# A change to a kernel

A Trainium2 kernel in raw Bass. Each change is traced through the code before it is run; then its result is given, and at the end why.

## The inputs

From the reference program:

~~~python
kernel_name = 'mk_seq_postln_d1_jaxref_r4_5f8911'
~~~

The reference program's inputs, by name, type and shape:

~~~text
L0_attn_x: float32 [4, 1024, 256]
L0_attn_Wq: float32 [256, 256]
L0_attn_bq: float32 [256]
L0_attn_Wdown: float32 [256, 64]
L0_attn_bdown: float32 [64]
L0_attn_Wup: float32 [64, 512]
L0_attn_bup: float32 [512]
L0_attn_Wout: float32 [256, 256]
L0_attn_bout: float32 [256]
L0_ffn_Wg: float32 [8, 256]
L0_ffn_W1: float32 [8, 1024, 256]
L0_ffn_b1: float32 [8, 1024]
L0_ffn_Wo: float32 [256, 512]
L0_ffn_bo: float32 [256]
~~~

## The kernel

This version passes the check below. Parts that the changes do not touch are left out, as marked.

~~~python
from contextlib import ExitStack
import numpy as np
import concourse.bass as bass
from concourse import mybir
F32 = mybir.dt.float32
BF16 = mybir.dt.bfloat16
U32 = mybir.dt.uint32
I32 = mybir.dt.int32
ALU = mybir.AluOpType
ACT = mybir.ActivationFunctionType
AX = mybir.AxisListType
# ... lines 12 to 17 stand in the diff
E, HID = 8, 512
TOPK = 2
T = N // P
GT = 4
NG = T // GT
U = 2 * GT
BR = P
CAP = N + BR
NB = N * TOPK // BR + E - 1
# ... lines 27 to 32 stand in the diff
    return {
        "eye": np.eye(P, dtype=np.float32),
        "before": np.triu(np.ones((P, P), np.float32), 1),
# ... lines 36 to 41 stand in the diff
    return ap.broadcast_to(shape)
def postln_kernel(nc, d, out):
    with ExitStack() as ctx:
        def sb(name, shape, dt=F32):
            return ctx.enter_context(nc.sbuf_tensor(name, shape, dt))
        def psum(name, shape):
# ... lines 48 to 56 stand in the diff
        before_b = sb("before_b", [P, P], BF16)
        ones_b = sb("ones_b", [P, P], BF16)
        iota8 = sb("iota8", [P, E])
        base8 = sb("base8", [P, E])
# ... lines 61 to 64 left out
        bq_split = sb("bq_split", [P, D + E], BF16)
        wout = sb("wout", [P, NC, D + E])
        by_split = sb("by_split", [P, D + E], BF16)
        wg = sb("wg", [P, NC, E])
# ... lines 69 to 78 stand in the diff
        def sb1(name, shape, dt=F32):
            return stage1.enter_context(nc.sbuf_tensor(name, shape, dt))
# ... lines 81 to 87 stand in the diff
        lx = sb1("lx", [P, U, E])
        sprod = sb1("sprod", [P, 2, DH, HG])
        smax = sb1("smax", [P, H])
        sdiff = sb1("sdiff", [P, 2, HG])
# ... lines 92 to 96 left out
        res = sb1("res", [P, 2, D])
# ... lines 98 to 101 left out
        mean_shift = sb1("mean_shift", [P, U])
# ... lines 103 to 116 left out
        pos_sel = sb1("pos_sel", [P, GT, TOPK, E])
        posi = sb1("posi", [P, 2, GT, TOPK], U32)
        count = sb("count", [P, E])
        count_i = sb("count_i", [P, E], I32)
# ... lines 121 to 127 stand in the diff
        expert_raw = sb("expert_raw", [P, 1])
# ... lines 129 to 132 left out
        iota_p = sb("iota_p", [P, 1])
        warm = sb("warm", [P, 1])
# ... lines 135 to 152 stand in the diff
        b1 = sprod_all.rearrange("p (e n) -> p e n", e=E)
# ... lines 154 to 163 stand in the diff
        ps_kv = psum("ps_kv", [P, 512])
# ... lines 165 to 179 left out
        topf = ps_o[:, 392:400].rearrange("p (t s) -> p t s", s=TOPK)
        posf = ps_o[:, 412:420].rearrange("p (t s) -> p t s", s=TOPK)
# ... lines 182 to 194 left out
        q_ready, kv_ready = sem("q_ready"), sem("kv_ready")
# ... lines 196 to 202 left out
        vprod_ready = sem("vprod_ready")
# ... lines 204 to 246 stand in the diff
        def after_waits(eng):
            eng.sem_inc(waits_met, 1)
        def slots(eng, slot):
# ... lines 250 to 255 stand in the diff
            return t, (j - lag) % U, steady or 0 <= t < T, (lambda k: steady or t >= k)
        def weight_chunks(m, j, steady):
            if j % GT == GT - 1:
                g, first = m * 2 + j // GT, 0
            elif j % GT == 0:
                g, first = m * 2 + j // GT - 1, 2
            else:
                return []
            return [(g, first), (g, first + 1)] if steady or 0 <= g < E else []
        def rounds(m, j, lag):
            return m * 2 + (j - lag - 2) // GT + 1
# ... lines 267 to 276 stand in the diff
                    slot(m, j, False)
        def block_of(m, j, lag, steady):
            t = m * 3 + (j - lag)
            return t, (j - lag) % 3, steady or 0 <= t < NB, (lambda k: steady or t >= k)
        def late_tile(m, j, lag, steady):
            t = m * U + (j - lag)
            return t, (j - lag) % U, steady or 0 <= t < T, (lambda k: steady or t >= k)
# ... lines 284 to 294 stand in the diff
            for name, buf in (("wdown", wdown), ("bdown", bdown), ("wup", wup)):
                sp.dma_start(buf[:], d[name]).then_inc(w_in, 16)
            sp.dma_start(xt[:, 1], d["xT"][1]).then_inc(xt_in[1], 16)
            sp.dma_start(eye[:], d["eye"]).then_inc(consts_in, 16)
            for t in range(2, GT):
                sp.dma_start(xt[:, t], d["xT"][t]).then_inc(xt_in[t], 16)
# ... lines 301 to 306 stand in the diff
                if live:
                    if past(GT):
                        sp.wait_ge(ln_step, LN * (t - GT) + 1)
                    sp.dma_start(xtok[:, jt % GT], d["x"][t]).then_inc(x_in[jt % GT], 16)
                t, jt, live, past = tile_of(m, j, -2, steady)
# ... lines 312 to 358 stand in the diff
        @block.tensor
        def _(pe):
            def setup_gate():
# ... lines 362 to 368 left out
                for c in range(NC):
                    mm = pe.matmul(ps_r[:, 3 * E:4 * E], bout_cols[:, c], wg[:, c], start=(c == 0), stop=(c == NC - 1))
                mm.then_inc(gate_mm, 1)
# ... lines 372 to 376 left out
            def slot(m, j, steady):
# ... lines 378 to 380 left out
                if live:
# ... lines 382 to 385 left out
                    for k in range(DH):
                        mm = pe.matmul(ps_s[:, 0:HG], eye[:], sprod[:, b, k], start=(k == 0), stop=(k == DH - 1))
# ... lines 388 to 398 left out
                if live:
# ... lines 400 to 402 left out
                    for c in range(NC):
                        mm = pe.matmul(ps_lat, wdown[:, c], xt[:, jt % GT, c], start=(c == 0), stop=(c == NC - 1))
# ... lines 405 to 431 left out
                if live:
# ... lines 433 to 437 left out
                    for k in range(GT):
                        mm = pe.matmul(ps_tot, ones_b[:], member[:, k], start=(k == 0), stop=(k == GT - 1))
# ... lines 440 to 442 left out
            for k in range(2):
                mm = pe.matmul(ps_r[:, k * P:(k + 1) * P], ones[:], diag[:, k], start=True, stop=True)
# ... lines 445 to 449 left out
            def block_slot(m, j, steady):
                b, jb, live, past = block_of(m, j, 2, steady)
# ... lines 452 to 461 left out
                b, jb, live, past = block_of(m, j, 3, steady)
                if live:
                    e = pe.value_load(tab_expert[0:1, bass.ds(b, 1)], min_val=0, max_val=E - 1)
                    pe.wait_ge(xt_copied, b + 1)
                    if past(3):
                        pe.wait_ge(g_ready, b - 2)
                    for half in (1, 0):
                        n = 0
                        for w, x in ((w1_hi, 0), (w1_hi, 1), (w1_lo, 0)):
                            for kc in range(NC):
                                at = kc * 2 * HID + half * HID
                                mm = pe.matmul(hidden_bank[jb][half][:], xts[:, jb, x, kc],
# ... lines 474 to 476 left out
                        mm.then_inc(hidden_ready, 1)
            block_slots(pe, block_slot)
            def late_slot(m, j, steady):
                t, jt, live, past = late_tile(m, j, 1, steady)
# ... lines 481 to 499 stand in the diff
            act.dma_start(xt[:, 0], d["xT"][0]).then_inc(xt_in[0], 16)
            act.dma_start(wq[:], d["wq"]).then_inc(wq_in, 16)
            act.wait_ge(w_in, 16 * WEIGHT_LOADS)
            def slot(m, j, steady):
                if m == T // U and j == 4:
# ... lines 505 to 510 stand in the diff
                    act.activation(gexp[:], gdiff[:], ACT.Exp).then_inc(gexp_ready, 1)
                t, jt, live, past = tile_of(m, j, 3, steady)
                if live:
                    act.wait_ge(ot_ready, t + 1)
                    act.wait_ge(lat_ready, t + 6 if steady else min(t + 6, T))
                    if past(1):
                        act.wait_ge(y_ready, t)
                    act.copy(ot[:].rearrange("p c k -> p (c k)"), ps_t[:, 0:D]).then_inc(ot_copied, 1)
                t, jt, live, past = tile_of(m, j, -2, steady)
                if live:
                    act.wait_ge(lat_ready, t + 1)
                    if past(2):
                        act.wait_ge(kv_ready, t - 1)
                    act.activation(lat[0:LAT, jt % 2], ps_lat[0:LAT], ACT.Identity, bias=bdown[:]).then_inc(lat_copied, 1)
# ... lines 525 to 532 left out
                if live:
# ... lines 534 to 536 left out
                    act.copy(qt[:, jt % 2], ps_q[:, 0:D]).then_inc(q_copied, 1)
                    if past(U):
                        act.wait_ge(lraw_ready, t - U + 1)
                    act.copy(lx[:, jt], ps_q[:, D:D + E]).then_inc(lx_copied, 1)
                    act.wait_ge(kv_ready, t + 1)
                    if past(GT):
                        act.wait_ge(vprod_ready, t - GT + 1)
                    act.copy(kv[:, jt % GT], ps_kv[:]).then_inc(kv_copied, 1)
                t, jt, live, past = tile_of(m, j, 4, steady)
                if live:
                    act.wait_ge(rstd_ready, t + 1)
# ... lines 548 to 562 stand in the diff
                    act.wait_ge(w1_in, 16 * (g + 1))
# ... lines 564 to 570 stand in the diff
            def block_slot(m, j, steady):
                b, jb, live, past = block_of(m, j, 2, steady)
                if live:
                    act.wait_ge(xrow_t, b + 1)
                    if past(3):
                        act.wait_ge(hidden_ready, 2 * (b - 2))
# ... lines 577 to 597 stand in the diff
                if live:
# ... lines 599 to 608 stand in the diff
        def _(pool):
# ... lines 610 to 615 left out
            pool.wait_ge(before_in, 16)
# ... lines 617 to 622 stand in the diff
                    b = jt % 2
                    pool.wait_ge(q_copied, t + 1)
                    pool.wait_ge(kv_copied, t + 1)
                    if past(2):
                        pool.wait_ge(scores_ready, t - 1)
                    qr = qt[:, b].rearrange("p (d h o) -> p d h o", h=H, o=1).broadcast_to([P, DH, H, H])
                    kr = kv[:, jt % GT, 0:D].rearrange("p (d o g) -> p d o g", o=1, g=H).broadcast_to([P, DH, H, H])
                    pool.tensor_tensor(sprod[:, b].rearrange("p d (h g) -> p d h g", h=H), qr, kr,
                                       ALU.mult).then_inc(sprod_ready, 1)
                t, jt, live, past = tile_of(m, j, 4, steady)
                if live:
                    b = jt % 2
                    pool.wait_ge(ln_step, LN * (t + 1))
                    if past(U):
                        pool.wait_ge(x1_ready, t - U + 1)
                        pool.wait_ge(route_step, ROUTE * (m * 2 + (j - 6) // GT - 1))
                    pool.tensor_tensor(rstd[:, jt:jt + 1], veps[:, b:b + 1], mhalf[:], ALU.pow).then_inc(rstd_ready, 1)
                for g, c in weight_chunks(m, j, steady):
                    pool.wait_ge(w1_hi_done, g + 1)
                    pool.tensor_tensor(
                        w1_lo[:, bass.ds(g, 1), c * 512:(c + 1) * 512].rearrange("p o n -> p (o n)"),
# ... lines 644 to 703 stand in the diff
                dve.wait_ge(bias_step, at + 1)
                dve.tensor_tensor(b_rest, row, b_hi, ALU.subtract).then_inc(bias_step, 1)
# ... lines 706 to 709 left out
                dve.tensor_tensor(row, b_rest, b_mid, ALU.subtract).then_inc(bias_step, 1)
# ... lines 711 to 719 stand in the diff
                if not steady and m == 0 and j == 4:
# ... lines 721 to 725 left out
                    dve.tensor_copy(wout[:, :, D:], ps_r[:, 0:NC * E].rearrange("p (c e) -> p c e", e=E)).then_inc(gate_set, 1)
# ... lines 727 to 733 left out
                q, k, routed, _ = group_of(m, j, steady)
# ... lines 735 to 831 left out
                if routed:
# ... lines 833 to 841 left out
                    dve.tensor_tensor(comb[:, bass.ds(q * GT, GT)], top[:, :, 0:TOPK],
                                      vinv.rearrange("p (t o) -> p t o", o=1).broadcast_to([P, GT, TOPK]),
                                      ALU.mult).then_inc(route_step, 1)
                if live2:
                    dve.wait_ge(vprod_ready, t2 + 1)
                    dve.tensor_reduce(osum, vprod[:], AX.X, ALU.add).then_inc(norm_step, 1)
                if routed:
                    dve.wait_ge(count_ready, q + 1)
                    run_b = run[:].rearrange("p (o e) -> p o e", o=1).broadcast_to([P, GT, E])
                    dve.tensor_tensor(pos8, ps_pos, run_b, ALU.add).then_inc(route_step, 1)
                    dve.wait_ge(route_step, at + 25)
                    for s in range(TOPK):
                        ins = dve.tensor_tensor(pos_sel[:, :, s], onehot[:, :, s], pos8, ALU.mult)
                    ins.then_inc(route_step, 1)
                    dve.tensor_tensor(run[:], run[:], ps_tot, ALU.add).then_inc(route_step, 1)
# ... lines 857 to 865 stand in the diff
                        dve.wait_ge(ot_ready, t2 - 1)
                    dve.tensor_tensor(
                        onorm[:, b2].rearrange("p (h d) -> p h d", h=H), osum.rearrange("p (h d) -> p h d", h=H),
# ... lines 869 to 875 stand in the diff
                step += 1
                ins.then_inc(table_step, 1)
                if then:
                    dve.wait_ge(table_step, step)
# ... lines 880 to 891 left out
            table(dve.scalar_tensor_tensor(out=row[:], in0=iota_p[:], scalar=float(BR), in1=row_raw[:],
                                           op0=ALU.mult, op1=ALU.add))
            table(dve.tensor_scalar(diag[:, 1], eye[:], expert[:], None, ALU.mult), then=False)
            table(dve.tensor_scalar(diag[:, 0], eye[:], row[:], None, ALU.mult), then=False)
            dve.wait_ge(tab_mm, 1)
# ... lines 897 to 913 stand in the diff
            dve.wait_ge(b1_in, 16 * E)
            def block_slot(m, j, steady):
                b, jb, live, past = block_of(m, j, 3, steady)
                if live:
                    lin, gate = hidden_bank[jb]
                    e = dve.value_load(tab_expert[0:1, bass.ds(b, 1)], min_val=0, max_val=E - 1)
                    def bias(half):
                        return b1[:, bass.ds(e, 1), half * HID:(half + 1) * HID].rearrange("p o n -> p (o n)")
                    dve.wait_ge(hidden_ready, 2 * b + 1)
                    dve.tensor_tensor(gate[:], gate[:], bias(1), ALU.add).then_inc(gate_biased, 1)
                    dve.wait_ge(hidden_ready, 2 * b + 2)
# ... lines 925 to 961 stand in the diff
                    after_waits(dve)
                    dve.bn_aggr(mv3[:, jt // GT, jt % GT], stats3[:, jt % GT]).then_inc(mv_ready, 1)
                g, k, live, past = late_group(m, j, 5, steady)
                if live:
                    dve.wait_ge(mv_ready, GT * (g + 1))
# ... lines 967 to 978 stand in the diff
    x = g["attn_x"].reshape(T, P, D)
    wup = g["attn_Wup"].reshape(LAT, H, 2, DH).transpose(0, 2, 3, 1).reshape(LAT, 2 * D)
    bup = g["attn_bup"].reshape(H, 2, DH).transpose(1, 2, 0).reshape(2 * D)
# ... lines 982 to 1019 left out
~~~

## The check

Each version is built for the chip and then run in the instruction-level simulator with its race detector on. The run must end, and the outputs must be finite and agree with the reference within bounds. A version can fail by a data race, a semaphore race, a deadlock, NaN or inf, wrong values, a read of memory that it has not written, or a refusal by the build. The simulator fills memory that was never written with NaN and refuses most reads of bytes that still belong to an earlier tile. The race detector takes semaphore waits and drains, with what follows from them, as order. Queue order serves between TensorE's matmuls and transposes, except in the row-tile case below; on another engine it does not order a compute instruction's write after an earlier compute instruction's read, whatever the distance. It also counts as data races, when nothing orders them, two engines on one PSUM bank and 32-partition quadrant, reads included; two matmuls from different row tiles of one tiling mode into one bank and quadrant; and two Pool instructions in which different Q7 cores both read or both write the same 16 partitions, the cores being counted from each operand's start partition. A wait on an engine's compute instruction covers its earlier compute instructions. Most reads of SBUF or PSUM bytes last written under another tensor's name are refused, padding included.

## Change 1, to the kernel above

~~~diff
--- before.py
+++ after.py
@@ -12,6 +12,7 @@
 P = 128
 N, D = 4096, 256
 NC = D // P
+XW = D + 1
 H, DH = 16, 16
 HG = H * H
 LAT = 64
@@ -27,6 +28,8 @@
 ZROW = E * CAP
 USED = N * TOPK // BR
 ROWS = ZROW + (NB - USED) * BR
+PADS = E + NB - USED
+G_ROWS = N * TOPK + PADS * BR
 LN_EPS, GATE_EPS = 1e-5, 1e-9
 QUARTER = DH ** -0.5
 def shape_constants():
@@ -36,6 +39,7 @@
         "ones": np.ones((P, P), np.float32),
         "iota8": np.ascontiguousarray(np.broadcast_to(np.arange(E, dtype=np.float32), (P, E))),
         "base8": np.ascontiguousarray(np.broadcast_to(np.arange(E, dtype=np.float32) * CAP, (P, E))),
+        "ids": np.arange(G_ROWS, dtype=np.uint32).reshape(TOPK * T + PADS, P).T,
         "iota_p": np.arange(P, dtype=np.float32).reshape(P, 1),
     }
 def bc(ap, shape):
@@ -48,9 +52,8 @@
             return ctx.enter_context(nc.psum_tensor(name, shape, F32))
         def sem(name):
             return ctx.enter_context(nc.semaphore(name))
-        routed_x = nc.dram_tensor("routed_x", (ROWS, D), F32, kind="Internal").ap()
-        x1_dram = nc.dram_tensor("x1_dram", (T, P, D), F32, kind="Internal").ap()
-        routed_g = nc.dram_tensor("routed_g", (NB * BR, HID), F32, kind="Internal").ap()
+        routed_x = nc.dram_tensor("routed_x", (ROWS, XW), F32, kind="Internal").ap()
+        routed_g = nc.dram_tensor("routed_g", (G_ROWS, HID), F32, kind="Internal").ap()
         eye = sb("eye", [P, P])
         before = sb("before", [P, P])
         ones = sb("ones_sb", [P, P])
@@ -69,10 +72,8 @@
         w1_hi = sb("w1_hi", [P, E, NC * 2 * HID], BF16)
         w1_lo = sb("w1_lo", [P, E, NC * 2 * HID], BF16)
         comb = sb("comb", [P, T, TOPK])
-        pos_x = sb("pos_x", [P, T, TOPK])
-        choice = sb("choice", [P, T, TOPK])
-        pos = sb("pos", [P, T, TOPK], U32)
-        shift = sb("shift", [P, T * TOPK])
+        x1 = sb("x1", [P, T, XW])
+        ids = sb("ids", [P, TOPK * T + PADS], U32)
         csum = sb("csum", [P, T])
         run = sb("run", [P, E])
         stage1 = ctx.enter_context(ExitStack())
@@ -81,7 +82,6 @@
         w1_raw = sb1("w1_raw", [P, NC * 2 * HID])
         xt = sb1("xt", [P, GT, NC, P])
         xtok = sb1("xtok", [P, GT, D])
-        x1 = sb1("x1", [P, U, D])
         lat = sb1("lat", [LAT + 1, 2, P])
         qt = sb1("qt", [P, 2, D])
         kv = sb1("kv", [P, GT, 2 * D])
@@ -121,7 +121,6 @@
         blocks_i = sb("blocks_i", [P, E], I32)
         blocks = sb("blocks", [P, E])
         blocks_to = sb("blocks_to", [P, E])
-        first_row = sb("first_row", [P, E])
         room = sb("room", [P, E])
         passed = sb("passed", [P, E])
         moved = sb("moved", [P, E])
@@ -135,18 +134,17 @@
         tab_expert = sb("tab_expert", [P, NB], I32)
         tab_row = sb("tab_row", [P, NB], I32)
         tab_end = sb("tab_end", [P, E], I32)
-        zeros = sb("zeros", [P, D])
+        pad = sb("pad", [P, D + PADS])
         CH = HID // P
-        wo = sb("wo", [P, CH, D])
-        xrow = sb("xrow", [P, 3, D])
+        wo_hi = sb("wo_hi", [P, CH, D], BF16)
+        wo_lo = sb("wo_lo", [P, CH, D], BF16)
         eye_b = sb("eye_b", [P, P], BF16)
-        xts = sb("xts", [P, 3, 2, NC, BR], BF16)
-        pick = sb("pick", [P, 2, GT, TOPK], U32)
         bo = sb("bo", [P, D])
         stats3 = sb("stats3", [P, GT, 6])
         mv3 = sb("mv3", [P, 2, GT, 2])
         veps3 = sb("veps3", [P, GT])
         mhalf3 = sb("mhalf3", [P, GT])
+        shift3 = sb("shift3", [P, 2, GT])
         rstd3 = sb("rstd3", [P, 2, GT])
         sprod_all = sprod[:].rearrange("p b d n -> p (b d n)")
         vprod_all = vprod[:].rearrange("p a g -> p (a g)")
@@ -154,10 +152,14 @@
         yg = sprod_all.rearrange("p (t s n) -> p t s n", t=U, s=TOPK)
         xsplit = w1_raw[:, 0:768].bitcast(BF16).rearrange("p (b s n) -> p b s n", b=3, s=2)
         mixed_g = w1_raw[:, 0:1024].rearrange("p (b n) -> p b n", b=2)
-        gt = w1_raw[:, 1024:2048].rearrange("p (b n) -> p b n", b=2)
-        of_expert = vprod_all[:, 3072:3072 + T * TOPK * E].rearrange("p (k e) -> p k e", e=E)
+        gt_hi = w1_raw[:, 1024:1536].bitcast(BF16).rearrange("p (b n) -> p b n", b=2)
+        gt_lo = w1_raw[:, 1536:2048].bitcast(BF16).rearrange("p (b n) -> p b n", b=2)
+        xrow = kv[:].rearrange("p b n -> p (b n)")[:, 0:6 * XW].rearrange("p (b n) -> p b n", b=6)
+        xts = xtok[:].rearrange("p b n -> p (b n)")[:, 0:3 * NC * BR].bitcast(BF16).rearrange(
+            "p (b s c n) -> p b s c n", b=3, s=2, c=NC)
+        wo = xt[:].rearrange("p b c n -> p (b c n)").rearrange("p (c n) -> p c n", c=CH)
         sig = vprod_all[:, 0:1536].rearrange("p (b n) -> p b n", b=3)
-        grow = vprod_all[:, 1536:3072].rearrange("p (b n) -> p b n", b=3)
+        grow = vprod_all[:, 1536:3584].rearrange("p (b n) -> p b n", b=4)
         res3 = vprod_all[:, 0:2048].rearrange("p (b t n) -> p b t n", b=2, t=GT)
         o3 = vprod_all[:, 2048:4096].rearrange("p (b t n) -> p b t n", b=2, t=GT)
         ps_q = psum("ps_q", [P, 512])
@@ -204,43 +206,41 @@
         norm_step = sem("norm_step")
         ot_ready, ot_copied = sem("ot_ready"), sem("ot_copied")
         y_ready, ln_step = sem("y_ready"), sem("ln_step")
+        ids_in, id_set, sent = sem("ids_in"), sem("id_set"), [[sem(f"sent{s}{n}") for n in range(GT)] for s in range(TOPK)]
         rstd_ready, x1_ready = sem("rstd_ready"), sem("x1_ready")
         lat_ones, count_consts, consts_in = sem("lat_ones"), sem("count_consts"), sem("consts_in")
-        x1_stored = sem("x1_stored")
         lx_copied, lraw_ready = sem("lx_copied"), sem("lraw_ready")
         gexp_ready, route_step = sem("gexp_ready"), sem("route_step")
         count_ready = sem("count_ready")
         w1_hi_done, w1_lo_done = sem("w1_hi_done"), sem("w1_lo_done")
         shift_step = sem("shift_step")
         const_set = sem("const_set")
-        scattered = [sem(f"scattered{n}") for n in range(GT)]
-        pos_kept = sem("pos_kept")
         stored = [sem(f"stored{k}") for k in range(2)]
         waits_met = sem("waits_met")
         w2_in = sem("w2_in")
-        table_step, zeros_set, tails_zeroed = sem("table_step"), sem("zeros_set"), sem("tails_zeroed")
+        table_step, pad_set, tails_padded = sem("table_step"), sem("pad_set"), sem("tails_padded")
         b1_in = sem("b1_in")
-        xrow_in = [sem(f"xrow_in{k}") for k in range(3)]
+        xrow_in = [sem(f"xrow_in{k}") for k in range(6)]
+        wo_in, wo_hi_done, wo_lo_done = sem("wo_in"), sem("wo_hi_done"), sem("wo_lo_done")
         x_hi_done, x_lo_done = sem("x_hi_done"), sem("x_lo_done")
         xrow_t, xt_copied, eye_b_set = sem("xrow_t"), sem("xt_copied"), sem("eye_b_set")
         tab_mm = sem("tab_mm")
         hidden_ready, gate_biased, lin_biased = sem("hidden_ready"), sem("gate_biased"), sem("lin_biased")
         sig_ready, g_ready = sem("sig_ready"), sem("g_ready")
-        g_out = [sem(f"g_out{k}") for k in range(3)]
-        picked = sem("picked")
+        g_out = [sem(f"g_out{k}") for k in range(4)]
         gathered = [sem(f"gathered{n}") for n in range(U)]
-        xr_in = [sem(f"xr_in{n}") for n in range(U)]
         scaled, mixed, biased = sem("scaled"), sem("mixed"), sem("biased")
-        gt_ready, gt_copied, wo_ready = sem("gt_ready"), sem("gt_copied"), sem("wo_ready")
+        gt_ready, gt_hi_done, gt_lo_done, wo_ready = sem("gt_ready"), sem("gt_hi_done"), sem("gt_lo_done"), sem("wo_ready")
         res3_ready, stats_ready, mv_ready = sem("res3_ready"), sem("stats_ready"), sem("mv_ready")
+        bias_clear, shift3_ready = sem("bias_clear"), sem("shift3_ready")
         veps3_ready, rstd3_ready, out_ready = sem("veps3_ready"), sem("rstd3_ready"), sem("out_ready")
         NORM, LN, ROUTE = 4, 4, 29
         SPLIT = 7
         WEIGHT_LOADS = 3
         W1C = NC * 2 * HID // 512
         CONST_LOADS = 8
-        LATE_LOADS = 3
-        TAB, TABLE = 17, 24
+        LATE_LOADS = 2
+        TAB, TABLE = 17, 18
         hidden_bank = [(ps_q, ps_kv), (ps_s, ps_t), (ps_y, ps_p)]
         gt_bank, wo_bank = [ps_q, ps_kv], [ps_s, ps_t]
         block = ctx.enter_context(nc.Block())
@@ -250,6 +250,7 @@
             for m in range(T // U + 1):
                 for j in range(U):
                     slot(m, j, False)
+            slot(T // U + 1, 0, False)
         def tile_of(m, j, lag, steady):
             lag += 2
             t = m * U + (j - lag)
@@ -267,10 +268,8 @@
         def group_of(m, j, steady):
             q = m * 2 + (j - 10) // GT
             return q, ((j - 10) // GT) % 2, j % GT == 2 and (steady or 0 <= q < NG), (lambda k: steady or q >= k)
-        def scatter_of(m, j, steady):
-            q, n = m * 2 + (j - 11) // GT, (j - 11) % GT
-            last = not steady and q == NG - 1
-            return q, range(GT) if last else (n,), ((j - 11) // GT) % 2, steady or 0 <= q < NG - 1 or last and n == 0
+        def g_out_done(eng, b):
+            eng.wait_ge(g_out[b % 4], 16 * (b // 4 + 1))
         def block_slots(eng, slot):
             for m in range(NB // 3 + 2):
                 for j in range(3):
@@ -284,11 +283,11 @@
         def late_group(m, j, lag, steady):
             g = m * 2 + (j - lag) // GT
             return g, ((j - lag) // GT) % 2, (j - lag) % GT == GT - 1 and (steady or 0 <= g < NG), (lambda k: steady or g >= k)
-        def zero_tails(eng, first):
+        def pad_tails(eng, first):
             eng.wait_ge(table_step, 1)
             for e in range(first, E, 2):
                 end = eng.value_load(tab_end[0:1, e:e + 1], min_val=e * CAP, max_val=e * CAP + N)
-                eng.dma_start(routed_x[bass.ds(end, BR)], zeros[:]).then_inc(tails_zeroed, 16)
+                eng.dma_start(routed_x[bass.ds(end, BR)], pad[:, e:e + XW]).then_inc(tails_padded, 16)
         @block.sync
         def _(sp):
             sp.dma_start(bq_row, d["bq"]).then_inc(bq_in, 16)
@@ -301,6 +300,7 @@
             for name, buf in (("wg", wg[:]), ("wout_t", wout_t), ("bout_cols", bout_cols), ("wout", wout[:, :, 0:D]),
                               ("iota8", iota8[:]), ("base8", base8[:]), ("base8", run[:])):
                 sp.dma_start(buf, d[name]).then_inc(consts_in, 16)
+            sp.dma_start(ids[:], d["ids"]).then_inc(ids_in, 16)
             sp.dma_start(by_row[:, 0:D], d["bout"]).then_inc(by_in, 16)
             def slot(m, j, steady):
                 t, jt, live, past = tile_of(m, j, 0, steady)
@@ -312,47 +312,40 @@
                 if live and past(GT):
                     sp.wait_ge(kv_ready, t - GT + 1)
                     sp.dma_start(xt[:, jt % GT], d["xT"][t]).then_inc(xt_in[jt % GT], 16)
-                t, jt, live, past = tile_of(m, j, 4, steady)
-                if live:
-                    sp.wait_ge(x1_ready, t + 1)
-                    sp.dma_start(x1_dram[t], x1[:, jt]).then_inc(x1_stored, 16)
-                    sp.wait_ge(x1_stored, 16 * (t + 1))
-                    after_waits(sp)
                 if j % GT == 1 and (steady or m * 2 + j // GT < E):
                     g = m * 2 + j // GT
                     if steady or g > 0:
                         sp.wait_ge(w1_lo_done, W1C * g)
                     sp.dma_start(w1_raw[:], d["w1"][g]).then_inc(w1_in, 16)
                 if not steady and m == 0 and j == GT:
-                    for name, buf in (("wo", wo), ("bo", bo), ("iota_p", iota_p)):
+                    for name, buf in (("bo", bo), ("iota_p", iota_p)):
                         sp.dma_start(buf[:], d[name]).then_inc(w2_in, 16)
-                    sp.wait_ge(zeros_set, 1)
+                    sp.wait_ge(pad_set, 2)
                     for k in range(NB - USED):
-                        sp.dma_start(routed_x[ZROW + k * BR:ZROW + (k + 1) * BR], zeros[:]).then_inc(tails_zeroed, 16)
+                        sp.dma_start(routed_x[ZROW + k * BR:ZROW + (k + 1) * BR], pad[:, E + k:E + k + XW]).then_inc(tails_padded, 16)
             slots(sp, slot)
-            zero_tails(sp, 0)
-            sp.wait_ge(tails_zeroed, 16 * (E + NB - USED))
-            for n in range(GT):
-                sp.wait_ge(scattered[n], 16 * TOPK * NG)
+            pad_tails(sp, 0)
+            sp.wait_ge(tails_padded, 16 * (E + NB - USED))
+            for s in range(TOPK):
+                for n in range(GT):
+                    sp.wait_ge(sent[s][n], 16 * NG)
             sp.wait_ge(table_step, TAB)
             def block_slot(m, j, steady):
                 b, jb, live, past = block_of(m, j, 0, steady)
                 if live:
-                    if past(3):
-                        sp.wait_ge(x_lo_done, b - 2)
+                    if past(6):
+                        g_out_done(sp, b - 6)
                     src = sp.value_load(tab_row[0:1, bass.ds(b, 1)], min_val=0, max_val=ROWS - BR)
-                    sp.dma_start(xrow[:, jb], routed_x[bass.ds(src, BR)]).then_inc(xrow_in[jb], 16)
-                b, jb, live, past = block_of(m, j, 4, steady)
-                if live:
-                    sp.wait_ge(g_ready, b + 1)
-                    sp.dma_start(routed_g.rearrange("(b p) n -> b p n", p=P)[b], grow[:, jb]).then_inc(g_out[jb], 16)
+                    sp.dma_start(xrow[:, b % 6], routed_x[bass.ds(src, BR)]).then_inc(xrow_in[b % 6], 16)
             block_slots(sp, block_slot)
+            for b in range(NB - 4, NB):
+                g_out_done(sp, b)
             def late_slot(m, j, steady):
                 t, jt, live, past = late_tile(m, j, 0, steady)
                 if live:
                     if past(U):
-                        sp.wait_ge(res3_ready, t - U + 1)
-                    sp.dma_start(x1[:, jt], x1_dram[t]).then_inc(xr_in[jt], 16)
+                        sp.wait_ge(mixed, t - U + 1)
+                    sp.dma_start(yg[:, jt], routed_g[0:N * TOPK].rearrange("(s t p) n -> t p s n", s=TOPK, p=P)[t]).then_inc(gathered[jt], 16)
             slots(sp, late_slot)
             for k in range(2):
                 sp.wait_ge(stored[k], 16 * NG // 2)
@@ -481,19 +474,25 @@
                 if live:
                     pe.wait_ge(mixed, t + 1)
                     if past(2):
-                        pe.wait_ge(gt_copied, t - 1)
+                        pe.wait_ge(gt_lo_done, t - 1)
                     for c in range(CH):
                         tr = pe.transpose(gt_bank[jt % 2][:, c * P:(c + 1) * P], mixed_g[:, jt % 2, c * P:(c + 1) * P], eye[:])
                     tr.then_inc(gt_ready, 1)
-                t, jt, live, past = late_tile(m, j, 2, steady)
-                if live:
-                    pe.wait_ge(gt_copied, t + 1)
+                t, jt, live, past = late_tile(m, j, 3, steady)
+                if live:
+                    pe.wait_ge(gt_hi_done, t + 1)
+                    pe.wait_ge(gt_lo_done, t + 1)
                     if past(2):
                         pe.wait_ge(res3_ready, t - 1)
-                    for c in range(CH):
-                        mm = pe.matmul(wo_bank[jt % 2][:, 0:D], gt[:, jt % 2, c * P:(c + 1) * P], wo[:, c],
-                                       start=(c == 0), stop=(c == CH - 1))
+                    n = 0
+                    for gg, w in ((gt_hi, wo_hi), (gt_lo, wo_hi), (gt_hi, wo_lo)):
+                        for c in range(CH):
+                            mm = pe.matmul(wo_bank[jt % 2][:, 0:D], gg[:, jt % 2, c * P:(c + 1) * P], w[:, c],
+                                           start=(n == 0), stop=(n == 3 * CH - 1))
+                            n += 1
                     mm.then_inc(wo_ready, 1)
+            pe.wait_ge(wo_hi_done, 1)
+            pe.wait_ge(wo_lo_done, 1)
             slots(pe, late_slot)
         @block.scalar
         def _(act):
@@ -505,6 +504,8 @@
                     act.wait_ge(scores_ready, T)
                     for e in range(E):
                         act.dma_start(b1[:, e], d["b1"][e]).then_inc(b1_in, 16)
+                    act.wait_ge(kv_ready, T)
+                    act.dma_start(wo, d["wo"]).then_inc(wo_in, 16)
                 q, k, live, past = group_of(m, j, steady)
                 if live:
                     act.wait_ge(route_step, ROUTE * q + 5)
@@ -548,15 +549,13 @@
                     if past(1):
                         act.wait_ge(x1_ready, t)
                     if past(U):
-                        act.wait_ge(scattered[jt % GT], 16 * TOPK * (rounds(m, j, 4) - 2))
-                        act.wait_ge(x1_stored, 16 * (t - U + 1))
                         act.wait_ge(route_step, ROUTE * (m * 2 + (j - 6) // GT - 1))
                     inverse = rstd[:, jt:jt + 1]
                     act.activation(neg_mean[:], mv[:, jt % 2, 0:1], ACT.Copy, scale=-1.0).then_inc(shift_step, 1)
                     act.wait_ge(shift_step, 2 * t + 1)
                     act.activation(mean_shift[:, jt:jt + 1], neg_mean[:], ACT.Copy, scale=inverse).then_inc(shift_step, 1)
                     act.wait_ge(shift_step, 2 * t + 2)
-                    act.activation(x1[:, jt], res[:, jt % 2], ACT.Identity, bias=mean_shift[:, jt:jt + 1],
+                    act.activation(x1[:, t, 0:D], res[:, jt % 2], ACT.Identity, bias=mean_shift[:, jt:jt + 1],
                                    scale=inverse).then_inc(x1_ready, 1)
                 if j % GT == 2 and (steady or m * 2 + j // GT < NG):
                     g = m * 2 + j // GT
@@ -564,7 +563,7 @@
                     act.copy(w1_hi[:, g], w1_raw[:]).then_inc(w1_hi_done, 1)
             slots(act, slot)
             act.activation(warm[:], mhalf[:], ACT.Sigmoid)
-            zero_tails(act, 1)
+            pad_tails(act, 1)
             act.wait_ge(w2_in, 16 * LATE_LOADS)
             act.copy(eye_b[:], eye[:]).then_inc(eye_b_set, 1)
             act.wait_ge(table_step, TAB)
@@ -577,21 +576,24 @@
                     act.copy(xts[:, jb].rearrange("p s c n -> p (s c n)"), ps_xt[:, 0:2 * NC * BR]).then_inc(xt_copied, 1)
                 b, jb, live, past = block_of(m, j, 1, steady)
                 if live:
-                    act.wait_ge(xrow_in[jb], 16 * (m + (j - 1) // 3 + 1))
+                    act.wait_ge(xrow_in[b % 6], 16 * (b // 6 + 1))
                     if past(3):
                         act.wait_ge(xrow_t, b - 2)
-                    act.copy(xsplit[:, jb, 0], xrow[:, jb]).then_inc(x_hi_done, 1)
+                    act.copy(xsplit[:, jb, 0], xrow[:, b % 6, 0:D]).then_inc(x_hi_done, 1)
                 b, jb, live, past = block_of(m, j, 3, steady)
                 if live:
                     act.wait_ge(gate_biased, b + 1)
                     if past(3):
                         act.wait_ge(g_ready, b - 2)
                     act.activation(sig[:, jb], hidden_bank[jb][1][:], ACT.Sigmoid).then_inc(sig_ready, 1)
+                if m == 4 and j == 0:
+                    act.wait_ge(wo_in, 16)
+                    act.copy(wo_hi[:], wo).then_inc(wo_hi_done, 1)
             block_slots(act, block_slot)
             def late_slot(m, j, steady):
                 t, jt, live, past = late_tile(m, j, 1, steady)
                 if live:
-                    act.wait_ge(gathered[jt], 32 * (m + (j - 1) // U + 1))
+                    act.wait_ge(gathered[jt], 16 * (m + (j - 1) // U + 1))
                     act.activation(yg[:, jt, 0], yg[:, jt, 0], ACT.Copy,
                                    scale=comb[:, bass.ds(t, 1), 0]).then_inc(scaled, 1)
                 t, jt, live, past = late_tile(m, j, 2, steady)
@@ -599,10 +601,16 @@
                     act.wait_ge(gt_ready, t + 1)
                     if past(2):
                         act.wait_ge(wo_ready, t - 1)
-                    act.copy(gt[:, jt % 2], gt_bank[jt % 2][:]).then_inc(gt_copied, 1)
+                    act.copy(gt_hi[:, jt % 2], gt_bank[jt % 2][:]).then_inc(gt_hi_done, 1)
                 g, k, live, past = late_group(m, j, 8, steady)
                 if live:
-                    act.wait_ge(out_ready, g + 1)
+                    act.wait_ge(shift3_ready, g + 1)
+                    if past(2):
+                        act.wait_ge(stored[k], 16 * (g // 2))
+                    for n in range(GT):
+                        act.activation(o3[:, k, n], res3[:, k, n], ACT.Identity, bias=shift3[:, k, n:n + 1],
+                                       scale=rstd3[:, k, n:n + 1]).then_inc(out_ready, 1)
+                    act.wait_ge(out_ready, GT * (g + 1))
                     act.dma_start(out.rearrange("(g n p) d -> g p n d", p=P, n=GT)[g], o3[:, k]).then_inc(stored[k], 16)
             slots(act, late_slot)
         @block.gpsimd
@@ -617,6 +625,27 @@
             pool.wait_ge(ones_in, 16)
             pool.tensor_copy(before_b[:], before[:]).then_inc(count_consts, 1)
             pool.tensor_copy(ones_b[:], ones[:]).then_inc(count_consts, 1)
+            def send(t, s):
+                q, n = divmod(t, GT)
+                if q > 0:
+                    pool.wait_ge(sent[s][n], 16 * q)
+                after_waits(pool)
+                pool.indirect_dma_start(routed_x, bass.IndirectOffsetOnAxis(ap=posi[:, q % 2, n, s:s + 1], axis=0),
+                                        x1[:, t], None).then_inc(sent[s][n], 16)
+            def send_first(t):
+                pool.wait_ge(route_step, ROUTE * (t // GT + 1))
+                pool.wait_ge(x1_ready, t + 1)
+                send(t, 0)
+            def send_second(t):
+                pool.wait_ge(sent[0][t % GT], 16 * (t // GT + 1))
+                pool.tensor_copy(x1[:, t, D:XW].bitcast(U32), ids[:, T + t:T + t + 1]).then_inc(id_set, 1)
+                pool.wait_ge(id_set, t + 3)
+                send(t, 1)
+            pool.memset(pad[:, 0:D], 0.0).then_inc(pad_set, 1)
+            pool.wait_ge(ids_in, 16)
+            pool.wait_ge(pad_set, 1)
+            pool.tensor_copy(pad[:, D:D + PADS].bitcast(U32), ids[:, TOPK * T:TOPK * T + PADS]).then_inc(pad_set, 1)
+            pool.tensor_copy(x1[:, :, D:XW].bitcast(U32), ids[:, 0:T].rearrange("p (t o) -> p t o", o=1)).then_inc(id_set, 2)
             def slot(m, j, steady):
                 t, jt, live, past = tile_of(m, j, 0, steady)
                 if live:
@@ -644,60 +673,47 @@
                         w1_raw[:, c * 512:(c + 1) * 512],
                         w1_hi[:, bass.ds(g, 1), c * 512:(c + 1) * 512].rearrange("p o n -> p (o n)"),
                         ALU.subtract).then_inc(w1_lo_done, 1)
-                q, tiles, k, routed = scatter_of(m, j, steady)
-                if routed:
-                    if tiles[0] == 0:
-                        pool.wait_ge(route_step, ROUTE * (q + 1))
-                    for n in tiles:
-                        if steady or q > 0:
-                            pool.wait_ge(scattered[n], 16 * TOPK * q)
-                        after_waits(pool)
-                        for s in range(TOPK):
-                            pool.indirect_dma_start(routed_x, bass.IndirectOffsetOnAxis(ap=posi[:, k, n, s:s + 1], axis=0),
-                                                    x1[:, k * GT + n], None).then_inc(scattered[n], 16)
+                t = m * U + j - 11
+                if 0 <= t < T - GT:
+                    send_first(t)
+                if 0 <= t - 1 < T - GT:
+                    send_second(t - 1)
+                if t == T - GT:
+                    for t in range(T - GT, T):
+                        send_first(t)
+                    for t in range(T - GT, T):
+                        send_second(t)
             slots(pool, slot)
             pool.memset(mhalf3[:], -0.5).then_inc(const_set, 1)
             pool.wait_ge(const_set, 2)
             pool.wait_ge(w2_in, 16 * LATE_LOADS)
             def block_slot(m, j, steady):
+                b, jb, live, past = block_of(m, j, 4, steady)
+                if live:
+                    pool.wait_ge(g_ready, b + 1)
+                    if past(4):
+                        g_out_done(pool, b - 4)
+                    after_waits(pool)
+                    pool.indirect_dma_start(
+                        routed_g, bass.IndirectOffsetOnAxis(ap=xrow[:, b % 6, D:XW].bitcast(U32), axis=0),
+                        grow[:, b % 4], None).then_inc(g_out[b % 4], 16)
                 b, jb, live, past = block_of(m, j, 1, steady)
                 if live:
                     pool.wait_ge(x_hi_done, b + 1)
                     if past(3):
                         pool.wait_ge(xrow_t, b - 2)
-                    pool.tensor_tensor(xsplit[:, jb, 1], xrow[:, jb], xsplit[:, jb, 0], ALU.subtract).then_inc(x_lo_done, 1)
+                    pool.tensor_tensor(xsplit[:, jb, 1], xrow[:, b % 6, 0:D], xsplit[:, jb, 0], ALU.subtract).then_inc(x_lo_done, 1)
             block_slots(pool, block_slot)
-            for k in range(3):
-                pool.wait_ge(g_out[k], 16 * len(range(k, NB, 3)))
-            pool.wait_ge(table_step, TABLE)
             def late_slot(m, j, steady):
-                t, jt, live, past = late_tile(m, j, 0, steady)
-                if live:
-                    k, n = jt // GT, jt % GT
-                    g = m * 2 + j // GT
-                    if n == 0:
-                        if past(U):
-                            for i in range(GT):
-                                pool.wait_ge(gathered[k * GT + i], 32 * m)
-                        pool.tensor_copy(pick[:, k], pos[:, bass.ds(t, GT)]).then_inc(picked, 1)
-                        pool.wait_ge(picked, g + 1)
-                    if past(U):
-                        pool.wait_ge(mixed, t - U + 1)
-                    after_waits(pool)
-                    for s in range(TOPK):
-                        pool.indirect_dma_start(
-                            yg[:, jt, s], None, routed_g,
-                            bass.IndirectOffsetOnAxis(ap=pick[:, k, n, s:s + 1], axis=0)).then_inc(gathered[jt], 16)
-                g, k, live, past = late_group(m, j, 7, steady)
+                g, k, live, past = late_group(m, j, 6, steady)
                 if live:
                     pool.wait_ge(veps3_ready, g + 1)
                     if past(2):
-                        pool.wait_ge(out_ready, g - 1)
+                        pool.wait_ge(out_ready, GT * (g - 1))
                     pool.tensor_tensor(rstd3[:, k], veps3[:], mhalf3[:], ALU.pow).then_inc(rstd3_ready, 1)
             slots(pool, late_slot)
         @block.vector
         def _(dve):
-            dve.memset(zeros[:], 0.0).then_inc(zeros_set, 1)
             def split_bias(row, out, first):
                 at = SPLIT * first
                 dve.tensor_copy(b_hi, row).then_inc(bias_step, 1)
@@ -711,9 +727,9 @@
                 dve.tensor_copy(out[32:33], b_mid[32:33]).then_inc(bias_step, 1)
                 dve.wait_ge(bias_step, at + 5)
                 dve.tensor_copy(out[64:65], row[64:65]).then_inc(bias_step, 1)
-            dve.memset(bq_split[:], 0.0).then_inc(zeros_set, 1)
-            dve.memset(by_split[:], 0.0).then_inc(zeros_set, 1)
-            dve.wait_ge(zeros_set, 3)
+            dve.memset(bq_split[:], 0.0).then_inc(bias_clear, 1)
+            dve.memset(by_split[:], 0.0).then_inc(bias_clear, 1)
+            dve.wait_ge(bias_clear, 2)
             dve.wait_ge(bq_in, 16)
             split_bias(bq_row, bq_split, 0)
             def slot(m, j, steady):
@@ -857,9 +873,12 @@
                     dve.wait_ge(route_step, at + 26)
                     dve.tensor_reduce(posf, pos_sel[:], AX.X, ALU.add).then_inc(route_step, 1)
                     dve.wait_ge(route_step, at + 28)
+                    if q >= 2:
+                        for s in range(TOPK):
+                            for n in range(GT):
+                                dve.wait_ge(sent[s][n], 16 * (q - 1))
+                        after_waits(dve)
                     dve.tensor_copy(posi[:, k], posf).then_inc(route_step, 1)
-                    dve.tensor_copy(pos_x[:, bass.ds(q * GT, GT)], posf)
-                    dve.tensor_copy(choice[:, bass.ds(q * GT, GT)], topf).then_inc(pos_kept, 1)
                 if live2:
                     dve.wait_ge(norm_step, NORM * t2 + 3)
                     if past2(2):
@@ -869,7 +888,7 @@
                         zinv[:].rearrange("p (h o) -> p h o", o=1).broadcast_to([P, H, DH]), ALU.mult).then_inc(norm_step, 1)
             slots(dve, slot)
             dve.wait_ge(w2_in, 16 * LATE_LOADS)
-            dve.wait_ge(pos_kept, NG)
+            dve.wait_ge(route_step, ROUTE * NG)
             step = 0
             def table(ins, then=True):
                 nonlocal step
@@ -897,17 +916,6 @@
             table(dve.tensor_copy(tab_row[:], ps_r[:, 0:NB]), then=False)
             table(dve.tensor_copy(tab_expert[:], ps_r[:, P:P + NB]), then=False)
             assert step == TAB
-            table(dve.tensor_tensor(first_row[:], blocks_to[:], blocks[:], ALU.subtract))
-            table(dve.scalar_tensor_tensor(out=first_row[:], in0=first_row[:], scalar=-float(BR), in1=base8[:],
-                                           op0=ALU.mult, op1=ALU.add))
-            choices = choice[:].rearrange("p t (s o) -> p (t s) o", o=1).broadcast_to([P, T * TOPK, E])
-            table(dve.tensor_tensor(of_expert, iota8[:].rearrange("p (o e) -> p o e", o=1)
-                                    .broadcast_to([P, T * TOPK, E]), choices, ALU.is_equal))
-            table(dve.tensor_tensor(of_expert, of_expert, first_row[:].rearrange("p (o e) -> p o e", o=1)
-                                    .broadcast_to([P, T * TOPK, E]), ALU.mult))
-            table(dve.tensor_reduce(shift[:], of_expert, AX.X, ALU.add))
-            table(dve.tensor_tensor(pos[:].rearrange("p t s -> p (t s)"), pos_x[:].rearrange("p t s -> p (t s)"),
-                                    shift[:], ALU.subtract), then=False)
             table(dve.tensor_tensor(csum[:], comb[:, :, 0], comb[:, :, 1], ALU.add), then=False)
             assert step == TABLE
             dve.wait_ge(table_step, TABLE)
@@ -925,37 +933,38 @@
                     dve.tensor_tensor(lin[:], lin[:], bias(0), ALU.add).then_inc(lin_biased, 1)
                     dve.wait_ge(sig_ready, b + 1)
                     dve.wait_ge(lin_biased, b + 1)
-                    if past(3):
-                        dve.wait_ge(g_out[jb], 16 * (m + (j - 3) // 3))
-                    dve.tensor_tensor(grow[:, jb], lin[:], sig[:, jb], ALU.mult).then_inc(g_ready, 1)
+                    if past(4):
+                        g_out_done(dve, b - 4)
+                    dve.tensor_tensor(grow[:, b % 4], lin[:], sig[:, jb], ALU.mult).then_inc(g_ready, 1)
+                    if b % 2 == 1 and b // 2 < T:
+                        t = b // 2
+                        dve.scalar_tensor_tensor(out=x1[:, t, 0:D], in0=bo[:], scalar=csum[:, t:t + 1],
+                                                 in1=x1[:, t, 0:D], op0=ALU.mult, op1=ALU.add).then_inc(biased, 1)
+                    if b == 12:
+                        dve.wait_ge(wo_hi_done, 1)
+                        dve.tensor_tensor(wo_lo[:], wo, wo_hi[:], ALU.subtract).then_inc(wo_lo_done, 1)
             block_slots(dve, block_slot)
             def late_slot(m, j, steady):
-                g, k, live, past = late_group(m, j, 8, steady)
-                if live:
-                    dve.wait_ge(rstd3_ready, g + 1)
-                    if past(2):
-                        dve.wait_ge(stored[k], 16 * (m + (j - 8) // U))
-                    for n in range(GT):
-                        ins = dve.tensor_scalar(o3[:, k, n], res3[:, k, n], mv3[:, k, n, 0:1], rstd3[:, k, n:n + 1],
-                                                ALU.subtract, ALU.mult)
-                    ins.then_inc(out_ready, 1)
                 t, jt, live, past = late_tile(m, j, 1, steady)
                 if live:
                     dve.wait_ge(scaled, t + 1)
                     if past(2):
                         dve.wait_ge(gt_ready, t - 1)
-                    dve.scalar_tensor_tensor(out=mixed_g[:, jt % 2], in0=yg[:, jt, 1], scalar=comb[:, bass.ds(t, 1), 1],
+                    dve.scalar_tensor_tensor(out=mixed_g[:, jt % 2], in0=yg[:, jt, 1], scalar=comb[:, t:t + 1, 1],
                                              in1=yg[:, jt, 0], op0=ALU.mult, op1=ALU.add).then_inc(mixed, 1)
-                    dve.wait_ge(xr_in[jt], 16 * (m + (j - 1) // U + 1))
-                    dve.scalar_tensor_tensor(out=x1[:, jt], in0=bo[:], scalar=csum[:, bass.ds(t, 1)],
-                                             in1=x1[:, jt], op0=ALU.mult, op1=ALU.add).then_inc(biased, 1)
-                t, jt, live, past = late_tile(m, j, 3, steady)
+                t, jt, live, past = late_tile(m, j, 2, steady)
+                if live:
+                    dve.wait_ge(gt_hi_done, t + 1)
+                    if past(2):
+                        dve.wait_ge(wo_ready, t - 1)
+                    dve.tensor_tensor(gt_lo[:, jt % 2], gt_bank[jt % 2][:], gt_hi[:, jt % 2], ALU.subtract).then_inc(gt_lo_done, 1)
+                t, jt, live, past = late_tile(m, j, 4, steady)
                 if live:
                     dve.wait_ge(wo_ready, t + 1)
                     dve.wait_ge(biased, t + 1)
                     if past(U):
-                        dve.wait_ge(out_ready, m * 2 + (j - 3) // GT - 1)
-                    dve.tensor_tensor(res3[:, jt // GT, jt % GT], wo_bank[jt % 2][:, 0:D], x1[:, jt], ALU.add).then_inc(res3_ready, 1)
+                        dve.wait_ge(out_ready, t // GT * GT - GT)
+                    dve.tensor_tensor(res3[:, jt // GT, jt % GT], wo_bank[jt % 2][:, 0:D], x1[:, t, 0:D], ALU.add).then_inc(res3_ready, 1)
                 t, jt, live, past = late_tile(m, j, 5, steady)
                 if live:
                     dve.wait_ge(stats_ready, t + 1)
@@ -967,12 +976,19 @@
                     if past(1):
                         dve.wait_ge(rstd3_ready, g)
                     dve.tensor_scalar(veps3[:], mv3[:, k, :, 1], LN_EPS, None, ALU.add).then_inc(veps3_ready, 1)
-                t, jt, live, past = late_tile(m, j, 3, steady)
+                t, jt, live, past = late_tile(m, j, 4, steady)
                 if live:
                     dve.wait_ge(res3_ready, t + 1)
                     if past(GT):
                         dve.wait_ge(mv_ready, t - GT + 1)
                     dve.bn_stats(stats3[:, jt % GT], res3[:, jt // GT, jt % GT]).then_inc(stats_ready, 1)
+                g, k, live, past = late_group(m, j, 7, steady)
+                if live:
+                    dve.wait_ge(rstd3_ready, g + 1)
+                    if past(2):
+                        dve.wait_ge(out_ready, GT * (g - 1))
+                    dve.scalar_tensor_tensor(out=shift3[:, k], in0=mv3[:, k, :, 0], scalar=-1.0, in1=rstd3[:, k],
+                                             op0=ALU.mult, op1=ALU.mult).then_inc(shift3_ready, 1)
             slots(dve, late_slot)
 def arrange(inputs):
     g = {k.split("_", 1)[1]: np.asarray(v) for k, v in inputs.items()}
~~~

### Trace

1. Hunks in order.
 - Constants: XW=257, PADS, G_ROWS and an `ids` input.
 - DRAM: `routed_x` gains a column, `routed_g` gets G_ROWS rows, `x1_dram` goes.
 - SBUF: `x1` becomes [P,32,257]; `ids`, `pad`, `wo_hi`, `wo_lo`, `shift3` are new; `xrow`, `xts`, `wo` become views of `kv`, `xtok`, `xt`; `grow` has four slots; gt splits into hi/lo.
 - Semaphores: `sent[s][n]`, `id_set`, `pad_set`, `g_out` x4, `xrow_in` x6 and others; LATE_LOADS 2, TABLE 18.
 - Loops: one extra slot; SP, PE, ACT, Pool and DVE bodies are rewritten so the second FFN half is scattered by id and loaded plainly.

2. Counts. NB = 64+7 = 71, USED = 64, PADS = 8+7 = 15, G_ROWS = 8192+1920 = 10112 = 79*128, so the `ids` reshape holds, and column c holds c*128+p. `pad` is 271 wide; the last slice, `pad[:, E + k:E + k + XW]` with k=6, ends at 271. For e>0 the data columns of a pad row contain id bits, read as tiny finite floats. Those rows carry ids at or above 8192, which the late load `routed_g[0:N * TOPK]` never reads.

3. Views. `kv` has 2048 words, `xrow` needs 1542. `xtok` has 1024, `xts` needs 768. `xt` has 1024, equal to 4*256 for `wo`. `grow` spans 1536:3584. Each stays under its own tensor's name. Are the old readers finished? SP and ACT wait `table_step, TAB`, issued by DVE after all its slots, so every DVE read and what it waited for (the Pool product through scores) is covered. `wo` goes into `xt` after `act.wait_ge(kv_ready, T)`, the semaphore SP already uses to reload `xt`; the PE order in front of it lies in unprinted lines.

4. Ids into `x1`. Pool writes every id column with `.then_inc(id_set, 2)`; `send_first(0)` does not wait on `id_set`. Is the DMA's read ordered? It waits `x1_ready`, which ACT raises after `rstd_ready`, a later Pool instruction; a wait on that covers the earlier copy. `send_second(t)` waits `sent[0]` for the first DMA, rewrites the column, then waits `id_set >= t+3` = 2+(t+1); calls run 0..27, then 28..31, so the counts match. The values, below 10112, are exact through fp32.

5. Extra slot and send times. Pool's t = slot-11; t=28 falls at slot 39, after `send_second(27)`. Slot 40 gives t=29, so neither branch fires; the printed tile and group predicates are dead there too. Group 7's routing falls at slot 38, before slot 39.

6. `posi` reuse. DVE waits `sent[s][n] >= 16*(q-1)` at slot 4q+10. Group q-2's last second send is at slot 4q+7, and needs routing from slot 4q+2. No cycle. Each new send on a semaphore follows `pool.wait_ge(sent[s][n], 16 * q)`, so one wait cannot be met by mixed increments.

7. Route totals. `pos_kept` was the DVE gate; it is now `ROUTE * NG`, and the 29th increment of a group is the `posi` copy. Of the table steps after TAB, six go and the `csum` one stays: 18. Removed waits `scattered` and `x1_stored` protected the eight-slot `x1`; with 32 slots no reuse remains, and the `route_step` wait for `mean_shift` stays.

8. Block phase. SP loads slot b%6 after `g_out_done(sp, b - 6)`. That scatter followed `g_ready`, hence the hi and lo splits; it also read the id column. Pool issues it at slot b-2, so no cycle. DVE writes `grow[:, b % 4]` after `g_out_done(dve, b - 4)`, issued at slot b against DVE's slot b+3. On one `g_out`, Pool waits for b-4 before issuing b. The values: b=70 gives 16*18 on sem 2, b=67 gives 16*17 on sem 3, all totals, so SP's final four waits cover every scatter. The Trainium skill demands unique indices within one scatter; token ids and a tail's pad ids are distinct. The zero blocks' rows depend on unprinted table lines.

9. In-block extras. `x1[:, t, 0:D]` is rewritten at b=1,3..63, after `hidden_ready`, behind SP's waits on all `sent`. `biased` reaches 32. `wo_hi` is made at ACT slot 12; DVE uses it at slot 15 (b=12). PE waits both before the late slots.

10. Late phase. `yg` overwrites `b1`; SP's `g_out` waits follow DVE's `lin_biased` wait, so bias reads are over. DVE writes `res3` over `sig`, which DVE itself read: `scaled` derives from `gathered`, from `g_out`, from `g_ready`, so a wait exists. PSUM: ACT reads the gt bank first, DVE waits `gt_hi_done`, and PE's rewrite waits `gt_lo_done, t - 1`. The Trainium skill counts two readers on one bank and quadrant as a collision, and this order avoids it.

11. Late groups. `res3` of group g waits `out_ready` 4g-4, raised by ACT at slot 4g+3 against DVE's 4g+4. ACT raises it after `shift3_ready`, so DVE's earlier reads of `mv3` precede `bn_aggr`'s rewrite. `rstd3` and `shift3` wait `GT * (g - 1)`, and `o3` waits `stored[k]` at 16*(g//2).

12. Pads and tails. `tails_padded` gets 7+4+4 = 15 DMAs, as awaited. ACT's `pad_tails` has only `table_step`, which follows later Pool work, covering `pad`. `w2_in` has two loads.

13. Space and legality. Net growth is about 17.8 KB per partition, mostly `x1`; the printed large tensors come to nearly 200 KB against the stated 208 KiB, and the total cannot be formed. The Trainium skill lists compute increments as 1, while `id_set` takes 2; whether the build objects is not shown. Operand placements are legal: no Pool PSUM access; the bf16 split keeps ample accuracy.

14. Weighing. No ordering fault was found. The riskiest access is the `xrow` id read by the scatter while SP reloads slots, closed by `g_out_done(sp, b - 6)`. Remaining risk is space, the increment of 2 and unprinted lines; a pass is forecast.

Verdict before the run: it passes the check (chance of passing: 76 in 100).

### Result

The version passed the check. It also gave the right result on a Trainium2 chip.

## Why change 1 passed

A near version failed with a data race:

~~~text
RaceCondition: Single-core race (core 0)
WRITE(routed_g) without proper synchronization with prior op WRITE(routed_g) that updates g_out3 to 272, but this WRITE only waited on g_out3 >= 256. Both are SDMA packets (numbered per (queue, engine) ring, over the whole run, in the order their producers registered them): prior is packet #133 on SWDGE queue 0 (qPoolDynamic) engine 15; current is packet #134 on SWDGE queue 0 (qPoolDynamic) engine 0: different SDMA engines of one queue, and nothing but a waited semaphore orders packets across engines. Remedy: wait the earlier DMA's semaphore before issuing the later one, or keep every packet o [cut]
[cut]
~~~

From that version to this one (the hunks that bear on the fault; 2 others are left out):

~~~diff
--- before.py
+++ after.py
@@ -29,4 +29,6 @@
 USED = N * TOPK // BR
 ROWS = ZROW + (NB - USED) * BR
+PADS = E + NB - USED
+G_ROWS = N * TOPK + PADS * BR
 LN_EPS, GATE_EPS = 1e-5, 1e-9
 QUARTER = DH ** -0.5
@@ -38,6 +40,5 @@
         "iota8": np.ascontiguousarray(np.broadcast_to(np.arange(E, dtype=np.float32), (P, E))),
         "base8": np.ascontiguousarray(np.broadcast_to(np.arange(E, dtype=np.float32) * CAP, (P, E))),
-        "ids": np.concatenate([np.arange(N * TOPK, dtype=np.uint32).reshape(TOPK * T, P).T,
-                               N * TOPK + np.arange(P, dtype=np.uint32).reshape(P, 1)], 1),
+        "ids": np.arange(G_ROWS, dtype=np.uint32).reshape(TOPK * T + PADS, P).T,
         "iota_p": np.arange(P, dtype=np.float32).reshape(P, 1),
     }
@@ -53,5 +54,5 @@
             return ctx.enter_context(nc.semaphore(name))
         routed_x = nc.dram_tensor("routed_x", (ROWS, XW), F32, kind="Internal").ap()
-        routed_g = nc.dram_tensor("routed_g", (N * TOPK + P, HID), F32, kind="Internal").ap()
+        routed_g = nc.dram_tensor("routed_g", (G_ROWS, HID), F32, kind="Internal").ap()
         eye = sb("eye", [P, P])
         before = sb("before", [P, P])
@@ -73,5 +74,5 @@
         comb = sb("comb", [P, T, TOPK])
         x1 = sb("x1", [P, T, XW])
-        ids = sb("ids", [P, TOPK * T + 1], U32)
+        ids = sb("ids", [P, TOPK * T + PADS], U32)
         csum = sb("csum", [P, T])
         run = sb("run", [P, E])
@@ -134,5 +135,5 @@
         tab_row = sb("tab_row", [P, NB], I32)
         tab_end = sb("tab_end", [P, E], I32)
-        zeros = sb("zeros", [P, XW])
+        pad = sb("pad", [P, D + PADS])
         CH = HID // P
         wo_hi = sb("wo_hi", [P, CH, D], BF16)
@@ -283,9 +284,9 @@
             g = m * 2 + (j - lag) // GT
             return g, ((j - lag) // GT) % 2, (j - lag) % GT == GT - 1 and (steady or 0 <= g < NG), (lambda k: steady or g >= k)
-        def zero_tails(eng, first):
+        def pad_tails(eng, first):
             eng.wait_ge(table_step, 1)
             for e in range(first, E, 2):
                 end = eng.value_load(tab_end[0:1, e:e + 1], min_val=e * CAP, max_val=e * CAP + N)
-                eng.dma_start(routed_x[bass.ds(end, BR)], zeros[:]).then_inc(tails_zeroed, 16)
+                eng.dma_start(routed_x[bass.ds(end, BR)], pad[:, e:e + XW]).then_inc(tails_padded, 16)
         @block.sync
         def _(sp):
@@ -320,10 +321,10 @@
                     for name, buf in (("bo", bo), ("iota_p", iota_p)):
                         sp.dma_start(buf[:], d[name]).then_inc(w2_in, 16)
-                    sp.wait_ge(zeros_set, 2)
+                    sp.wait_ge(pad_set, 2)
                     for k in range(NB - USED):
-                        sp.dma_start(routed_x[ZROW + k * BR:ZROW + (k + 1) * BR], zeros[:]).then_inc(tails_zeroed, 16)
+                        sp.dma_start(routed_x[ZROW + k * BR:ZROW + (k + 1) * BR], pad[:, E + k:E + k + XW]).then_inc(tails_padded, 16)
             slots(sp, slot)
-            zero_tails(sp, 0)
-            sp.wait_ge(tails_zeroed, 16 * (E + NB - USED))
+            pad_tails(sp, 0)
+            sp.wait_ge(tails_padded, 16 * (E + NB - USED))
             for s in range(TOPK):
                 for n in range(GT):
@@ -641,8 +642,8 @@
                 pool.wait_ge(id_set, t + 3)
                 send(t, 1)
-            pool.memset(zeros[:], 0.0).then_inc(zeros_set, 1)
+            pool.memset(pad[:, 0:D], 0.0).then_inc(pad_set, 1)
             pool.wait_ge(ids_in, 16)
-            pool.wait_ge(zeros_set, 1)
-            pool.tensor_copy(zeros[:, D:XW].bitcast(U32), ids[:, TOPK * T:TOPK * T + 1]).then_inc(zeros_set, 1)
+            pool.wait_ge(pad_set, 1)
+            pool.tensor_copy(pad[:, D:D + PADS].bitcast(U32), ids[:, TOPK * T:TOPK * T + PADS]).then_inc(pad_set, 1)
             pool.tensor_copy(x1[:, :, D:XW].bitcast(U32), ids[:, 0:T].rearrange("p (t o) -> p t o", o=1)).then_inc(id_set, 2)
             def slot(m, j, steady):
~~~

The easiest place to break is the `routed_g` scatter. Pool waits only for block b-4 before sending block b (`g_out_done(pool, b - 4)`), so up to four scatters are in flight and blocks must not share a destination row. Token ids are unique across blocks. Pad rows are unique because `"ids": np.arange(G_ROWS, dtype=np.uint32).reshape(TOPK * T + PADS, P).T` gives 15 pad columns of 128 ids, and `pad[:, e:e + XW]` ends on column D+e, a different id column for each tail and, with E+k, for each spare block.

In the near version every pad row took its id from one column, `N * TOPK + np.arange(P, ...)`, so any two blocks with pad rows wrote some of the same rows. The message, which names no rows, fits that: the prior WRITE(routed_g) raises g_out3 to 272 = 16*17, which is block 67, and the later write had only g_out3 >= 256 behind it, block 63's total. The later one is likely block 68, whose own wait is on g_out0; the message does not name it.

The deciding rule, in the message: nothing but a waited semaphore orders DMA packets on different SDMA engines. Rows from 8192 up are never read by `routed_g[0:N * TOPK]`, so harm on a chip from the near version is doubtful; not run.

The trace in hindsight. The forecast was right. Step 2 counted the 15 pad columns and the 10112 rows, and step 8 the `g_out` waits, but uniqueness was tested only "within one scatter"; that two scatters in flight must not share pad rows was not put as a question, and step 14 named the `xrow` reload as riskiest. The pass settles the doubts of step 13 on space and on the `id_set` increment of 2, and those of steps 3 and 8 that rested on left-out lines: the PE reads of `xt` and the table's choice of spare blocks. The space sum there stayed an estimate.

To carry over. When a plain store becomes a scatter by ids carried in the data, check that ids, padding included, are unique across all scatters that can be in flight together, not only within one.
